# A change to a kernel

A Trainium2 kernel in Tile for eight cores. Each change is traced through the code before it is run; then its result is given, and at the end why.

## The inputs

From the reference program:

~~~python
kernel_name = 'mk_flamingo_gated_d1_seqx_r4_ab5aec'
~~~

The reference program's inputs, by name, type and shape, before any split over the cores:

~~~text
x: bfloat16 [4, 512, 512]
ctx_2048: bfloat16 [4, 1024, 512]
g_xattn: bfloat16 [1]
g_ffn: bfloat16 [1]
L0_xattn_wq: bfloat16 [512, 512]
L0_xattn_bq: bfloat16 [512]
L0_xattn_wkv: bfloat16 [1024, 512]
L0_xattn_bkv: bfloat16 [1024]
L0_xattn_wp: bfloat16 [512, 512]
L0_xattn_bp: bfloat16 [512]
L0_ffn_gate_w: bfloat16 [512, 1536]
L0_ffn_up_w: bfloat16 [512, 1536]
L0_ffn_down_w: bfloat16 [1536, 512]
L0_ffn_gate_scale: bfloat16 [1536]
L0_ffn_up_scale: bfloat16 [1536]
L0_ffn_down_scale: bfloat16 [512]
~~~

## The kernel

This version passes the check below.

~~~python
from contextlib import ExitStack
import concourse.bass as bass
from concourse import mybir
from concourse.libnrt import PhysicalAddress, get_dma_mask_from_physical
from concourse.masks import make_identity
from concourse.replica_groups import logical_to_physical_core_id
FP = mybir.dt.float32
BF = mybir.dt.bfloat16
U16 = mybir.dt.uint16
I32 = mybir.dt.int32
ACT = mybir.ActivationFunctionType
ALU = mybir.AluOpType
AX = mybir.AxisListType
PSUM = bass.MemoryType.PSUM
SUM_LO, SUM_HI = 1e-20, 1e25
MAGIC = 12582912.0
SCALE = 1.0 / (32.0 ** 0.5)
ALL8 = ("core_a", "core_b", "hbm")
BATCH = ("core_a", "core_b")
def input_shard_spec():
    return {
        "x": (BATCH, "hbm", None),
        "ctx_2048": (BATCH, "hbm", None),
        "L0_xattn_wq": ("hbm", None),
        "L0_xattn_bq": ("hbm",),
        "L0_xattn_wp": (ALL8, None),
        "L0_ffn_gate_w": (BATCH, "hbm"),
        "L0_ffn_up_w": (BATCH, "hbm"),
        "L0_ffn_down_w": (None, ALL8),
        "L0_ffn_gate_scale": ("hbm",),
        "L0_ffn_up_scale": ("hbm",),
        "L0_ffn_down_scale": (ALL8,),
    }
def _phys(arm, r):
    return logical_to_physical_core_id(arm.logical - arm.logical % 8 + r, arm.node_id_4)
def _target(arm, r):
    ph = _phys(arm, r)
    pa = PhysicalAddress.from_phys(ph, node_id=arm.node_id_4)
    return dict(
        pid=pa.pnc,
        routing_id=pa.rid,
        dma_engine_mask=get_dma_mask_from_physical(arm.pa.phys, ph),
    )
def _count(arm, src, dst):
    return bin(get_dma_mask_from_physical(_phys(arm, src), _phys(arm, dst))).count("1")
def kernel(tc, ins, outs):
    nc = tc.nc
    out = outs[0]
    V, S, G, T = nc.vector, nc.scalar, nc.gpsimd, nc.tensor
    POOL = mybir.EngineType.Pool
    with ExitStack() as st:
        sb = st.enter_context(tc.tile_pool(name="sb", bufs=1))
        wk = st.enter_context(tc.tile_pool(name="wk", bufs=2))
        pp = st.enter_context(tc.tile_pool(name="pp", bufs=4))
        ps = st.enter_context(tc.tile_pool(name="ps", bufs=1, space=PSUM))
        def s_tile():
            return ps.tile([128, 2, 512], FP, tag="s", bufs=2, name="s")
        def b_tile(dt=FP):
            return ps.tile([128, 512] if dt == FP else [128, 1024], dt, tag="b", bufs=3, name="b")
        ctx_sb = sb.tile([128, 4, 512], BF, name="ctx_sb")
        cv = ins["ctx_2048"].rearrange("a (t p) c -> p (a t) c", p=128)
        x_sb = sb.tile([128, 2, 512], BF, name="x_sb")
        xv = ins["x"].rearrange("a (t p) c -> p (a t) c", p=128)
        wq_sb = sb.tile([128, 2, 512], BF, name="wq_sb")
        wkv_sb = sb.tile([128, 4, 512], BF, name="wkv_sb", tag="wkv_sb")
        S.dma_start(out=ctx_sb[:, 0:2], in_=cv[:, 0:2])
        nc.sync.dma_start(out=x_sb[:, 0], in_=xv[:, 0])
        wqv = ins["L0_xattn_wq"].rearrange("(t p) c -> p t c", p=128)
        nc.sync.dma_start(out=wq_sb[:, 0], in_=wqv[:, 0])
        S.dma_start(out=ctx_sb[:, 2:4], in_=cv[:, 2:4])
        spid = nc.sync.partition_id()
        h256 = (spid % 2) * 256
        wkv = ins["L0_xattn_wkv"]
        bkv = ins["L0_xattn_bkv"]
        bk_sb = sb.tile([128, 2], BF, name="bk_sb")
        bq_sb = sb.tile([128, 2], BF, name="bq_sb")
        bv_b = sb.tile([128, 256], BF, name="bv_b")
        bp_b = sb.tile([128, 512], BF, name="bp_b")
        g_b = sb.tile([128, 2], BF, name="g_b")
        wp_sb = sb.tile([64, 512], BF, name="wp_sb")
        gud = sb.tile([128, 2304], BF, name="gud")
        sc_b = sb.tile([128, 1600], BF, name="sc_b")
        nc.sync.dma_start(out=wkv_sb[:, 0:2], in_=wkv[bass.ds(h256, 256), :].rearrange("(t p) c -> p t c", p=128))
        nc.sync.dma_start(out=bk_sb[:], in_=bkv[bass.ds(h256, 256)].rearrange("(t p) -> p t", p=128))
        nc.sync.dma_start(out=bq_sb[:], in_=ins["L0_xattn_bq"].rearrange("(t p) -> p t", p=128))
        nc.sync.dma_start(out=wq_sb[:, 1], in_=wqv[:, 1])
        nc.sync.dma_start(out=wkv_sb[:, 2:4], in_=wkv[bass.ds(h256 + 512, 256), :].rearrange("(t p) c -> p t c", p=128))
        nc.sync.dma_start(out=x_sb[:, 1], in_=xv[:, 1])
        nc.sync.dma_start(out=gud[:, 0:768], in_=ins["L0_ffn_gate_w"][:, :])
        nc.sync.dma_start(out=gud[:, 768:1536], in_=ins["L0_ffn_up_w"][:, :])
        nc.sync.dma_start(out=sc_b[:, 0:768], in_=ins["L0_ffn_gate_scale"][:].partition_broadcast(128))
        nc.sync.dma_start(out=sc_b[:, 768:1536], in_=ins["L0_ffn_up_scale"][:].partition_broadcast(128))
        nc.sync.dma_start(out=wp_sb[:], in_=ins["L0_xattn_wp"][:, :])
        nc.sync.dma_start(out=gud[:, 1536:2304].rearrange("p (c o) -> p c o", c=12),
                          in_=ins["L0_ffn_down_w"].rearrange("(c p) o -> p c o", p=128))
        nc.sync.dma_start(out=sc_b[:, 1536:1600], in_=ins["L0_ffn_down_scale"][:].partition_broadcast(128))
        nc.sync.dma_start(out=g_b[:, 1:2], in_=ins["g_ffn"][:].partition_broadcast(128))
        nc.sync.dma_start(out=g_b[:, 0:1], in_=ins["g_xattn"][:].partition_broadcast(128))
        nc.sync.dma_start(out=bv_b[:], in_=bkv[bass.ds(h256 + 512, 256)].partition_broadcast(128))
        nc.sync.dma_start(out=bp_b[:], in_=ins["L0_xattn_bp"][:].partition_broadcast(128))
        ms = tc.manual_schedule(engines={mybir.EngineType.PE, mybir.EngineType.Activation, mybir.EngineType.DVE})
        ms.__enter__()
        junk = sb.tile([128, 512], BF, name="junk")
        V.memset(junk[:], 1.0)
        warm = sb.tile([128, 1], FP, name="warm")
        V.memset(warm[:], 0.0)
        S.activation(warm[:], warm[:], ACT.Tanh)
        ident = sb.tile([128, 128], BF, name="ident")
        make_identity(nc, ident[:])
        ones = sb.tile([128, 1], BF, name="ones")
        V.memset(ones[:], 1.0)
        magic = sb.tile([128, 1], FP, name="magic")
        V.memset(magic[:], MAGIC)
        mhalf = sb.tile([128, 1], FP, name="mhalf")
        V.memset(mhalf[:], -0.5)
        tg = sb.tile([128, 2], FP, name="tg")
        bkf = sb.tile([128, 2], FP, name="bkf")
        bqf = sb.tile([128, 2], FP, name="bqf")
        ctxS = sb.tile([128, 4, 512], BF, name="ctxS")
        ctxR = sb.tile([128, 4, 512], BF, name="ctxR")
        xT = [sb.tile([128, 4, 128], BF, name=f"xT{t}") for t in range(2)]
        xR = [sb.tile([128, 4, 128], BF, name=f"xR{t}") for t in range(2)]
        payp = sb.tile([128, 4, 64], BF, name="payp")
        payg = sb.tile([128, 1536], BF, name="payg")
        payd = sb.tile([128, 12, 64], BF, name="payd")
        allp = sb.tile([128, 8, 256], BF, name="allp")
        allg = sb.tile([128, 8, 1536], BF, name="allg")
        alld = sb.tile([128, 8, 768], BF, name="alld")
        oS = [sb.tile([128, 256], BF, name=f"oS{t}") for t in range(2)]
        oR = [sb.tile([128, 256], BF, name=f"oR{t}") for t in range(2)]
        fin = [sb.tile([128, 512], BF, name=f"fin{t}") for t in range(2)]
        land0 = sb.tile([128, 8, 512], BF, name="land0")
        land1 = [sb.tile([128, 8, 256], BF, name=f"land1{t}") for t in range(2)]
        oS2 = [sb.tile([128, 256], BF, name=f"oS2{t}") for t in range(2)]
        oR2 = [sb.tile([128, 256], BF, name=f"oR2{t}") for t in range(2)]
        fin2 = [sb.tile([128, 512], BF, name=f"fin2{t}") for t in range(2)]
        land2 = [sb.tile([128, 8, 512], BF, name=f"land2{t}") for t in range(2)]
        bad1 = sb.tile([1, 16], FP, name="bad1")
        bad8 = sb.tile([1, 8, 16], FP, name="bad8")
        cc = st.enter_context(tc.collective(
            replica_groups=[list(range(8))],
            shared_outs=[ctxR[:], xR[0][:], xR[1][:], allp[:], allg[:], alld[:], oR[0][:], oR[1][:],
                         land0[:], land1[0][:], land1[1][:],
                         bad8[:], oR2[0][:], oR2[1][:], land2[0][:], land2[1][:]],
            sems=16,
        ))
        s_c, s_x0, s_x1, s_wp, s_wg, s_wd, s_o0, s_o1, s_f0, s_f1, s_f2, s_bad, s_p0, s_p1, s_g0, s_g1 = cc.sems
        def pair_send(dst, src, sem):
            for arm in tc.SwitchCoreId([POOL]):
                me = arm.logical % 8
                cc.remote_dma(dst[:], src[:], remote_sem=sem, **_target(arm, me ^ 1))
                cc.wait_inc(sem, _count(arm, me ^ 1, me), acquire=[dst[:]])
        def transpose4(dst, src_blocks, copier):
            n = src_blocks[0].shape[0]
            p = b_tile(BF)
            for k in range(4):
                T.transpose(p[:, k * n:(k + 1) * n], src_blocks[k], ident[:n, :n])
            copier(dst, p[:, 0:4 * n].rearrange("p (k n) -> p k n", k=4))
        def vcopy(o, i):
            V.tensor_copy(o, i)
        def acopy(o, i):
            S.activation(o, i, ACT.Copy)
        def ctx_tile(t):
            transpose4(ctxS[:, :, t * 128:(t + 1) * 128], [ctx_sb[:, t, k * 128:(k + 1) * 128] for k in range(4)], acopy)
        def ln_stats(src, tag):
            stt = wk.tile([128, 6], FP, name=f"st{tag}", tag="bnst")
            V.bn_stats(stt[:], src)
            mv = sb.tile([128, 2], FP, name=f"mv{tag}")
            V.bn_aggr(mv[:], stt[:])
            ve = sb.tile([128, 1], FP, name=f"ve{tag}")
            V.tensor_scalar(ve[:], mv[:, 1:2], 1e-5, None, op0=ALU.add)
            rstd = sb.tile([128, 1], FP, name=f"rstd{tag}")
            G.tensor_tensor(rstd[:], ve[:], mhalf[:], op=ALU.pow)
            return mv[:, 0:1], rstd
        def quant(dst, src, scl, sx, first=None, rest=None):
            rest = rest or V
            n, w = src.shape[0], src.shape[1]
            a = wk.tile([128, 512], FP, name="qa", tag="qa")
            if first is S:
                S.activation(a[:n, :w], src, ACT.Identity, bias=magic[:n], scale=scl)
            else:
                V.tensor_scalar(a[:n, :w], src, scl, MAGIC, op0=ALU.mult, op1=ALU.add)
            b = wk.tile([128, 512], FP, name="qb", tag="qb")
            rest.tensor_scalar(b[:n, :w], a[:n, :w], MAGIC + 127.0, MAGIC - 127.0, op0=ALU.min, op1=ALU.max)
            if sx is None:
                rest.tensor_scalar(dst, b[:n, :w], MAGIC, None, op0=ALU.subtract)
            else:
                rest.tensor_scalar(dst, b[:n, :w], MAGIC, sx, op0=ALU.subtract, op1=ALU.mult)
        xst = {}
        def x_stats(t):
            mean, rstd = ln_stats(x_sb[:, t], f"x{t}")
            xc = wk.tile([128, 512], FP, name="xc", tag="xc")
            V.tensor_scalar(xc[:], x_sb[:, t], mean, None, op0=ALU.subtract)
            am = sb.tile([128, 1], FP, name=f"am{t}")
            V.tensor_reduce(am[:], xc[:], axis=AX.X, op=ALU.max, apply_absolute_value=True)
            xst[t] = rstd, xc, am
        def x_quant(t):
            rstd, xc, am = xst[t]
            sx = sb.tile([128, 1], FP, name=f"sx{t}")
            V.tensor_scalar(sx[:], am[:], rstd[:], 1.0 / 127.0, op0=ALU.mult, op1=ALU.mult)
            V.tensor_scalar(sx[:], sx[:], 1e-8, None, op0=ALU.max)
            iv = sb.tile([128, 1], FP, name=f"iv{t}")
            V.reciprocal(iv[:], sx[:])
            V.tensor_scalar(iv[:], iv[:], rstd[:], None, op0=ALU.mult)
            xd = wk.tile([128, 512], BF, name="xd", tag="xd")
            quant(xd[:], xc[:], iv[:], sx[:])
            xst[t] = xd
        def x_out(t):
            transpose4(xT[t][:], [xst[t][:, k * 128:(k + 1) * 128] for k in range(4)], vcopy)
            pair_send(xR[t], xT[t], (s_x0, s_x1)[t])
        wqT = sb.tile([128, 4, 256], BF, name="wqT")
        wqs, wqi, wqd = [], [], []
        def wq_stats(j):
            am = sb.tile([128, 1], FP, name=f"wam{j}")
            V.tensor_reduce(am[:], wq_sb[:, j], axis=AX.X, op=ALU.max, apply_absolute_value=True)
            sw = sb.tile([128, 1], FP, name=f"wqs{j}")
            V.tensor_scalar(sw[:], am[:], 1.0 / 127.0, 1e-8, op0=ALU.mult, op1=ALU.max)
            iv = sb.tile([128, 1], FP, name=f"wiv{j}")
            V.reciprocal(iv[:], sw[:])
            wqs.append(sw)
            wqi.append(iv)
        def wq_quant(j, rest):
            wd = sb.tile([128, 512], BF, name=f"wd{j}")
            quant(wd[:], wq_sb[:, j], wqi[j][:], None, S, rest)
            wqd.append(wd)
        def wq_out(j):
            transpose4(wqT[:, :, j * 128:(j + 1) * 128], [wqd[j][:, k * 128:(k + 1) * 128] for k in range(4)], vcopy)
        wkvT = sb.tile([128, 4, 512], BF, name="wkvT")
        def wkv_tile(t, copier):
            transpose4(wkvT[:, :, t * 128:(t + 1) * 128], [wkv_sb[:, t, k * 128:(k + 1) * 128] for k in range(4)], copier)
        kT = [sb.tile([128, 1024], BF, name=f"kT{j}") for j in range(2)]
        qT = [sb.tile([128, 4, 128], BF, name=f"qT{j}") for j in range(2)]
        vS = sb.tile([128, 8, 8, 33], BF, name="vS")
        G.memset(vS[:, :, :, 32:33], 1.0)
        def ctx_rhs(half, k):
            return (ctxS, ctxR)[half][:, k, :]
        def k_proj(j, half, act):
            p = b_tile()
            for k in range(4):
                T.matmul(p[:], wkvT[:, k, j * 128:(j + 1) * 128], ctx_rhs(half, k), start=(k == 0), stop=(k == 3))
            o = kT[j][:, half * 512:(half + 1) * 512]
            if act:
                S.activation(o, p[:], ACT.Identity, bias=bkf[:, j:j + 1])
            else:
                V.tensor_scalar(o, p[:], bkf[:, j:j + 1], None, op0=ALU.add)
        def q_proj(j, slot):
            src = (xT[0], xR[0], xR[1], xT[1])[slot]
            p = b_tile()
            for k in range(4):
                T.matmul(p[:, 0:128], wqT[:, k, j * 128:(j + 1) * 128], src[:, k, :], start=(k == 0), stop=(k == 3))
            V.tensor_scalar(qT[j][:, slot, :], p[:, 0:128], wqs[j][:], bqf[:, j:j + 1], op0=ALU.mult, op1=ALU.add)
        def v_proj(kp, act):
            p = b_tile()
            for i in range(2):
                half, kk = kp // 2, (kp % 2) * 2 + i
                for k in range(4):
                    T.matmul(p[:, i * 256:(i + 1) * 256], ctx_rhs(half, k)[:, kk * 128:(kk + 1) * 128], wkvT[:, k, 256:512],
                             start=(k == 0), stop=(k == 3))
            o = vS[:, 2 * kp:2 * kp + 2, :, 0:32]
            i = p[:].rearrange("p (c h d) -> p c h d", c=2, h=8)
            if act:
                S.activation(o, i, ACT.Copy)
            else:
                V.tensor_copy(o, i)
        def prep_exp():
            eb = sb.tile([128, 2304], U16, name="eb")
            em = eb[:].bitcast(BF)
            for lo, hi in ((0, 1536), (1536, 2304)):
                V.tensor_scalar(eb[:, lo:hi], gud[:, lo:hi].bitcast(U16), 0x7F80, None, op0=ALU.bitwise_and)
                V.tensor_scalar(em[:, lo:hi], em[:, lo:hi], 2.0 ** -6, 1.5 * 2.0 ** 20, op0=ALU.max, op1=ALU.mult)
                yield
            xst["em"] = em
        def round_e4m3(E, lo, hi):
            em = xst["em"]
            t1 = wk.tile([128, 768], FP, name="t1", tag="t1")
            E.tensor_tensor(t1[:], gud[:, lo:hi], em[:, lo:hi], op=ALU.add)
            t2 = wk.tile([128, 768], FP, name="t2", tag="t2")
            E.tensor_tensor(t2[:], t1[:], em[:, lo:hi], op=ALU.subtract)
            return t2
        def bcast(dst, src, sem):
            inc = cc.remote_dma_broadcast_einops(dst[:], src, remote_sem=sem, repeat="R p f -> S p R f")
            cc.wait_inc(sem, inc, acquire=[dst[:]])
        def prep_gate_up():
            for E, lo in ((V, 0), (G, 768)):
                t2 = round_e4m3(E, lo, lo + 768)
                E.tensor_tensor(payg[:, lo:lo + 768], t2[:], sc_b[:, lo:lo + 768], op=ALU.mult)
            bcast(allg, payg[:], s_wg)
        def prep_down():
            t2 = round_e4m3(G, 1536, 2304)
            ds2 = sb.tile([128, 64], FP, name="ds2")
            V.tensor_scalar(ds2[:], sc_b[:, 1536:1600], tg[:, 1:2], 0.5, op0=ALU.mult, op1=ALU.mult)
            G.tensor_tensor(payd[:], t2[:].rearrange("p (k i) -> p k i", k=12),
                            ds2[:].unsqueeze(1).broadcast_to([128, 12, 64]), op=ALU.mult)
            bcast(alld, payd[:].rearrange("p k i -> p (k i)"), s_wd)
        def prep_wp():
            am = sb.tile([64, 1], FP, name="wpam")
            V.tensor_reduce(am[:], wp_sb[:], axis=AX.X, op=ALU.max, apply_absolute_value=True)
            sw = sb.tile([64, 1], FP, name="wps")
            V.tensor_scalar(sw[:], am[:], 1.0 / 127.0, 1e-8, op0=ALU.mult, op1=ALU.max)
            iv = sb.tile([64, 1], FP, name="wpiv")
            V.reciprocal(iv[:], sw[:])
            wd = wk.tile([128, 512], BF, name="wd", tag="xd")
            quant(wd[:64], wp_sb[:], iv[:], sw[:])
            yield 0
            transpose4(payp[:], [wd[:64, k * 128:(k + 1) * 128] for k in range(4)], vcopy)
            bcast(allp, payp[:].rearrange("p k n -> p (k n)"), s_wp)
            yield 256
        def gate_w(k, c, base):
            o = base + (c % 6) * 128
            return allg[:, 2 * k + c // 6, o:o + 128]
        def down_w(c, r0, r1):
            return alld[:, r0:r1, c * 64:(c + 1) * 64]
        tiles = [(sl, hp, half) for sl in range(4) for half in range(2) for hp in range(4)]
        s_of, p_of, o_of = {}, {}, {}
        def qk(n):
            sl, hp, half = tiles[n]
            j, r0 = hp // 2, (hp % 2) * 64
            s = s_tile()
            for kk in range(4):
                for hh in range(2):
                    r = r0 + 32 * hh
                    T.matmul(s[:, hh, kk * 128:(kk + 1) * 128],
                             kT[j][r:r + 32, half * 512 + kk * 128: half * 512 + (kk + 1) * 128],
                             qT[j][r:r + 32, sl, :], start=True, stop=True, tile_position=(r, 0))
            s_of[n] = s
        def ex(n):
            p = pp.tile([128, 2, 512], BF, name="p", tag="p")
            S.activation(p[:], s_of.pop(n)[:], ACT.Exp, scale=SCALE)
            p_of[n] = p
        def o_tile():
            return ps.tile([128, 512], FP, tag="o", bufs=1, name="o")
        def o_view(t):
            return t[:, 0:264].rearrange("p (h d) -> p h d", h=8)
        def dummy(t, cols, start=False):
            while cols > 0:
                T.matmul(t[:, 384:512], junk[:, 0:128], junk[:, 128:256], start=start, stop=True, skip_group_check=True)
                cols -= 128
        def scale_rows(dst, op, rc):
            t = wk.tile([128, 256], FP, name="on", tag="on")
            V.tensor_tensor(t[:].rearrange("p (h d) -> p h d", h=8), op[:, :, 0:32],
                            rc[:].unsqueeze(2).broadcast_to([128, 8, 32]), op=ALU.mult)
            V.tensor_tensor(dst, t[:], bv_b[:], op=ALU.add)
        def pv(n):
            sl, hp, half = tiles[n]
            if n % 8 == 0:
                o_of[sl] = o_tile()
            op, p = o_view(o_of[sl]), p_of.pop(n)
            for hh in range(2):
                for kk in range(4):
                    hd = hp * 2 + hh
                    T.matmul(op[:, hd, :], p[:, hh, kk * 128:(kk + 1) * 128], vS[:, half * 4 + kk, hd, :],
                             start=(n % 8 == 0 and hh == 0 and kk == 0), stop=(half == 1 and kk == 3), skip_group_check=True)
        sums = sb.tile([128, 4, 8], FP, name="sums")
        def check_sums():
            ok = sb.tile([128, 32], FP, name="ok")
            fl = sums[:].rearrange("p s h -> p (s h)")
            V.tensor_scalar(ok[:], fl, SUM_LO, None, op0=ALU.is_ge)
            V.scalar_tensor_tensor(ok[:], fl, SUM_HI, ok[:], op0=ALU.is_le, op1=ALU.mult)
            okm = sb.tile([128, 1], FP, name="okm")
            V.tensor_reduce(okm[:], ok[:], axis=AX.X, op=ALU.min)
            bad = sb.tile([128, 1], BF, name="bad")
            V.tensor_scalar(bad[:], okm[:], -1.0, 1.0, op0=ALU.mult, op1=ALU.add)
            pc = o_tile()
            T.matmul(pc[0:1, 0:1], bad[:], ones[:], start=True, stop=True)
            V.memset(bad1[:], 0.0)
            V.tensor_copy(bad1[:, 0:1], pc[0:1, 0:1])
            inc = cc.remote_dma_broadcast_einops(bad8[:], bad1[:], remote_sem=s_bad, repeat="R p f -> S p R f")
            cc.wait_inc(s_bad, inc, acquire=[bad8[:]])
            nbad = sb.tile([1, 1], I32, name="nbad")
            tot = sb.tile([1, 1], FP, name="tot")
            V.tensor_reduce(tot[:], bad8[:], axis=AX.XY, op=ALU.add)
            V.tensor_copy(nbad[:], tot[:])
            return nbad
        def norm(sl, dst):
            op = o_view(o_of[sl])
            V.tensor_copy(sums[:, sl, :], op[:, :, 32])
            rc = wk.tile([128, 8], FP, name="rc", tag="rc")
            V.reciprocal(rc[:], sums[:, sl, :])
            scale_rows(dst, op, rc)
        wr = {}
        def wp_rel():
            gp = G.partition_id()
            wpr = wr[0] = sb.tile([128, 4, 512], BF, name="wpr", tag="wkv_sb")
            hh = (gp % 2) * 128
            src = allp
            for i in range(2):
                for e in range(2):
                    off = (hh + e * 64) if i == 0 else (128 - hh + e * 64)
                    G.tensor_copy(wpr[:, 2 * i + e, :].rearrange("p (r o) -> p r o", r=8), src[:, :, bass.ds(off, 64)])
        def block(t, own, other, dst, tail, v=""):
            am2 = sb.tile([128, 2], FP, name=f"oam2{v or t}")
            V.tensor_reduce(am2[:, 1:2], other[:], axis=AX.X, op=ALU.max, apply_absolute_value=True)
            V.tensor_reduce(am2[:, 0:1], own[:], axis=AX.X, op=ALU.max, apply_absolute_value=True)
            so = sb.tile([128, 1], FP, name=f"so{v or t}")
            V.tensor_tensor(so[:], am2[:, 0:1], am2[:, 1:2], op=ALU.max)
            V.tensor_scalar(so[:], so[:], 1.0 / 127.0, 1e-8, op0=ALU.mult, op1=ALU.max)
            iv = sb.tile([128, 1], FP, name=f"oiv{v or t}")
            V.reciprocal(iv[:], so[:])
            oq = wk.tile([128, 512], BF, name="oq", tag="xd")
            quant(oq[:, 0:256], own[:], iv[:], None)
            quant(oq[:, 256:512], other[:], iv[:], None)
            V.tensor_scalar(so[:], so[:], tg[:, 0:1], None, op0=ALU.mult)
            for _ in range(3):
                yield 0
            oT = sb.tile([128, 4, 128], BF, name=f"oT{v or t}", tag=f"oT{0 if v else t}")
            transpose4(oT[:], [oq[:, k * 128:(k + 1) * 128] for k in range(4)], vcopy)
            yield 512
            yield 0
            p = b_tile()
            for k in range(4):
                T.matmul(p[:], oT[:, k, :], wr[0][:, k, :], start=(k == 0), stop=(k == 3))
                if k == 1:
                    yield 1024
            x1 = sb.tile([128, 512], FP, name=f"x1{v or t}", tag=f"x1{0 if v else t}")
            V.scalar_tensor_tensor(x1[:], p[:], so[:], xb[t][:], op0=ALU.mult, op1=ALU.add)
            mean, rstd = ln_stats(x1[:], f"f{v or t}")
            xn = wk.tile([128, 512], BF, name="xn", tag="xd")
            V.tensor_scalar(xn[:], x1[:], mean, rstd[:], op0=ALU.subtract, op1=ALU.mult)
            yield 1024
            for _ in range(3):
                yield 0
            xnT = sb.tile([128, 4, 128], BF, name=f"xnT{v or t}", tag=f"xnT{0 if v else t}")
            transpose4(xnT[:], [xn[:, k * 128:(k + 1) * 128] for k in range(4)], vcopy)
            yield 512
            yield 0
            fu = sb.tile([128, 12, 128], BF, name=f"fu{v or t}", tag=f"fu{0 if v else t}")
            def act(g, gp, up):
                th = wk.tile([128, 512], FP, name="th", tag="qa")
                S.activation(th[:], gp, ACT.Tanh, scale=0.5)
                tt = wk.tile([128, 512], FP, name="tt", tag="qb")
                V.scalar_tensor_tensor(tt[:], th[:], 1.0, gp, op0=ALU.add, op1=ALU.mult)
                V.tensor_tensor(fu[:, g * 4:(g + 1) * 4, :].rearrange("p c n -> p (c n)"), up, tt[:], op=ALU.mult)
            for g in range(3):
                if tail:
                    s = s_tile()
                    pw = (s[:, 0, :], s[:, 1, :])
                else:
                    pw = (b_tile()[:], b_tile()[:])
                for w, base in ((0, 0), (1, 768)):
                    for c4 in range(4):
                        for k in range(4):
                            T.matmul(pw[w][:, c4 * 128:(c4 + 1) * 128], gate_w(k, g * 4 + c4, base), xnT[:, k, :],
                                     start=(k == 0), stop=(k == 3))
                        if w and c4 == 3:
                            act(g, *pw)
                        yield 512
            p = b_tile()
            nh = 2 if tail else 1
            for h in range(nh):
                cols = slice(h * 512 // nh, (h + 1) * 512 // nh)
                for c in range(12):
                    T.matmul(p[:, cols], fu[:, c, :], down_w(c, h * 8 // nh, (h + 1) * 8 // nh), start=(c == 0), stop=(c == 11))
                    if c < 11:
                        yield 512 // nh
                V.tensor_tensor(dst[:, cols], p[:, cols], x1[:, cols], op=ALU.add)
                yield 1
        def final_send(land, src, sem):
            for arm in tc.SwitchCoreId([POOL]):
                me = arm.logical % 8
                cc.remote_dma(land[:, me, :], src, remote_sem=sem, **_target(arm, 0))
                if me == 0:
                    cc.wait_inc(sem, sum(_count(arm, r, 0) for r in range(8)), acquire=[land[:]])
        def store(land, t, cols):
            with tc.If(spid == 0):
                for hb in range(2):
                    nc.sync.dma_start(out=out.rearrange("b (h q p) c -> q h p b c", h=2, q=2)[t, hb][:, :, cols],
                                      in_=land[:].rearrange("p (b h) c -> h p b c", h=2)[hb])
        own0 = sb.tile([128, 256], BF, name="own0")
        own1 = sb.tile([128, 256], BF, name="own1")
        xb = []
        def run(gens, budget):
            done = 0
            while gens and done < budget:
                c = next(gens[0], None)
                if c is None:
                    gens.pop(0)
                elif c == 0:
                    break
                else:
                    done += c
            return done
        wt = o_tile()
        dummy(wt, 1920, True)
        ctx_tile(0)
        ctx_tile(1)
        x_stats(0)
        wq_stats(0)
        ctx_tile(2)
        ctx_tile(3)
        pair_send(ctxR, ctxS, s_c)
        wq_quant(0, G)
        wkv_tile(0, acopy)
        x_quant(0)
        V.tensor_copy(bkf[:], bk_sb[:])
        V.tensor_copy(bqf[:], bq_sb[:])
        dummy(wt, 512, True)
        k_proj(0, 0, True)
        wkv_tile(1, acopy)
        k_proj(1, 0, True)
        wq_out(0)
        x_out(0)
        dummy(wt, 256, True)
        q_proj(0, 0)
        wq_stats(1)
        wq_quant(1, V)
        qk(0)
        qk(1)
        wkv_tile(2, vcopy)
        wkv_tile(3, vcopy)
        wq_out(1)
        q_proj(1, 0)
        def late_consts():
            S.activation(tg[:], g_b[:], ACT.Tanh)
            for t in range(2):
                b = sb.tile([128, 512], FP, name=f"xb{t}")
                V.scalar_tensor_tensor(b[:], bp_b[:], tg[:, 0:1], x_sb[:, t], op0=ALU.mult, op1=ALU.add)
                xb.append(b)
        def rest():
            yield from prep_wp()
            late_consts()
            prep_down()
            x_stats(1)
            yield 0
            x_quant(1)
            yield 0
            yield 0
            yield 0
            x_out(1)
            yield 512
            for slot in (3, 2):
                for j in range(2):
                    q_proj(j, slot)
                    yield 512
        def first(n):
            if n == 0:
                v_proj(0, False)
            elif n == 1:
                k_proj(0, 1, True)
                v_proj(1, False)
            elif n == 2:
                k_proj(1, 1, True)
                for _ in prep_exp():
                    pass
            elif n == 3:
                v_proj(2, False)
            elif n == 4:
                v_proj(3, False)
            elif n == 5:
                q_proj(0, 1)
                q_proj(1, 1)
                prep_gate_up()
        gens = [rest()]
        for n in range(34):
            if n < 32:
                ex(n)
            if n + 2 < 32:
                qk(n + 2)
            m = n - 2
            if n < 6:
                first(n)
            if m >= 0:
                pv(m)
                if m == 7:
                    norm(0, own0[:])
                if m == 15:
                    norm(1, oS[0][:])
                    pair_send(oR[0], oS[0], s_o0)
                    wp_rel()
                if m == 18:
                    gens.append(block(0, own0, oR[0], fin[0], False))
                if m == 23:
                    norm(2, oS[1][:])
                    pair_send(oR[1], oS[1], s_o1)
                done = run(gens, 1024) if n > 5 else 1024
                if done < 512 and m % 8 != 7:
                    dummy(o_of[tiles[m][0]], 512 - done)
        norm(3, own1[:])
        wt = o_tile()
        last = [block(1, own1, oR[1], fin[1], True)]
        step = 0
        while last:
            c = next(last[0], None)
            if c is None:
                break
            if c == 0:
                if gens:
                    run(gens, 2048)
                else:
                    dummy(wt, 768, True)
            if not gens and not step:
                step = 1
                final_send(land0, fin[0][:], s_f0)
                nbad = check_sums()
                wt = o_tile()
            if c == 1 and step == 1:
                step = 2
                final_send(land1[0], fin[1][:, 0:256], s_f1)
        store(land0, 0, slice(0, 512))
        final_send(land1[1], fin[1][:, 256:512], s_f2)
        store(land1[0], 1, slice(0, 256))
        store(land1[1], 1, slice(256, 512))
        ms.__exit__(None, None, None)
        def exact(sl, dst):
            op = o_view(o_tile())
            for hd in range(8):
                j, r = hd // 4, (hd % 4) * 32
                s = s_tile()
                for half in range(2):
                    T.matmul(s[:, half, :], qT[j][r:r + 32, sl, :], kT[j][r:r + 32, half * 512:(half + 1) * 512],
                             start=True, stop=True, tile_position=(r, 0))
                mx = wk.tile([128, 1], FP, name="mx", tag="mx")
                V.tensor_reduce(mx[:], s[:], axis=AX.XY, op=ALU.max)
                V.tensor_scalar(mx[:], mx[:], -SCALE, None, op0=ALU.mult)
                p = pp.tile([128, 2, 512], BF, name="p", tag="p")
                S.activation(p[:], s[:], ACT.Exp, bias=mx[:], scale=SCALE)
                tp = b_tile(BF)
                for kc in range(8):
                    T.transpose(tp[:, kc * 128:(kc + 1) * 128], p[:, kc // 4, (kc % 4) * 128:(kc % 4 + 1) * 128], ident[:])
                pT = pp.tile([128, 8, 128], BF, name="pT", tag="p")
                V.tensor_copy(pT[:].rearrange("p k q -> p (k q)"), tp[:])
                for kc in range(8):
                    T.matmul(op[:, hd, :], pT[:, kc, :], vS[:, kc, hd, :], start=(kc == 0 and hd == 0), stop=(kc == 7),
                             skip_group_check=True)
            rc = wk.tile([128, 8], FP, name="rc", tag="rc")
            V.reciprocal(rc[:], op[:, :, 32])
            scale_rows(dst, op, rc)
        flag = nc.values_load(nbad[0:1, 0:1], min_val=0, max_val=1024)
        with tc.If(flag > 0):
            exact(1, oS2[0][:])
            pair_send(oR2[0], oS2[0], s_p0)
            exact(2, oS2[1][:])
            pair_send(oR2[1], oS2[1], s_p1)
            exact(0, own0[:])
            exact(3, own1[:])
            for t, own, sem in ((0, own0, s_g0), (1, own1, s_g1)):
                for _ in block(t, own, oR2[t], fin2[t], True, "x"):
                    pass
                final_send(land2[t], fin2[t][:], sem)
                store(land2[t], t, slice(0, 512))
~~~

## The check

Each version is built for the chip and then run in the instruction-level simulator with its race detector on. The run must end, and the outputs must be finite and agree with the reference within bounds. A version can fail by a data race, a semaphore race, a deadlock, NaN or inf, wrong values, a read of memory that it has not written, or a refusal by the build. The simulator fills memory that was never written with NaN and refuses most reads of bytes that still belong to an earlier tile. Tile gives a tile its slot at its first write; tiles of one tag take their slots in the order in which the code first writes them, while other ready work may be reordered; a deadlock over slots is found when the kernel is built.

## Change 1, to the kernel above

~~~diff
--- before.py
+++ after.py
@@ -332,9 +332,9 @@
         def o_view(t):
             return t[:, 0:264].rearrange("p (h d) -> p h d", h=8)
         def dummy(t, cols, start=False):
-            while cols > 0:
-                T.matmul(t[:, 384:512], junk[:, 0:128], junk[:, 128:256], start=start, stop=True, skip_group_check=True)
-                cols -= 128
+            w = 512 if start else 128
+            for _ in range(cols // w):
+                T.matmul(t[:, 512 - w:512], junk[:, 0:128], junk[:, 0:w], start=start, stop=True, skip_group_check=True)
         def scale_rows(dst, op, rc):
             t = wk.tile([128, 256], FP, name="on", tag="on")
             V.tensor_tensor(t[:].rearrange("p (h d) -> p h d", h=8), op[:, :, 0:32],
@@ -480,31 +480,32 @@
                     done += c
             return done
         wt = o_tile()
-        dummy(wt, 1920, True)
+        dummy(wt, 3072, True)
         ctx_tile(0)
         ctx_tile(1)
         x_stats(0)
         wq_stats(0)
+        dummy(wt, 512, True)
         ctx_tile(2)
         ctx_tile(3)
         pair_send(ctxR, ctxS, s_c)
-        wq_quant(0, G)
-        wkv_tile(0, acopy)
         x_quant(0)
         V.tensor_copy(bkf[:], bk_sb[:])
         V.tensor_copy(bqf[:], bq_sb[:])
+        dummy(wt, 1024, True)
+        wkv_tile(0, acopy)
+        wq_quant(0, V)
+        k_proj(0, 0, True)
         dummy(wt, 512, True)
-        k_proj(0, 0, True)
         wkv_tile(1, acopy)
+        x_out(0)
+        wq_out(0)
         k_proj(1, 0, True)
-        wq_out(0)
-        x_out(0)
-        dummy(wt, 256, True)
         q_proj(0, 0)
+        qk(0)
+        qk(1)
         wq_stats(1)
         wq_quant(1, V)
-        qk(0)
-        qk(1)
         wkv_tile(2, vcopy)
         wkv_tile(3, vcopy)
         wq_out(1)
~~~

### Trace

1. The diff, hunk by hunk.
- `dummy`: width `w` is 512 with `start=True` and 128 otherwise. The output is `t[:, 512 - w:512]`, the moving operand is `junk[:, 0:w]`, and the trip count is `cols // w`. It touches the "o" PSUM tag (`bufs=1`) and `junk`.
- Start-up dummies: 1920 becomes 3072; a 512 is added before `ctx_tile(2)`, and a 1024 before `wkv_tile(0)`; the 256 goes away; a 512 now follows `k_proj(0, 0, True)`.
- `wq_quant(0, G)` becomes `wq_quant(0, V)` and moves after `x_quant(0)` and `wkv_tile(0, acopy)`. Tags "qa" and "qb" are touched.
- `x_out(0)` and `wq_out(0)` swap and move before `k_proj(1, 0, True)`. Tag "b" and semaphore `s_x0` are touched.
- `qk(0)` and `qk(1)` move before `wq_stats(1)` and `wq_quant(1, V)`. Tag "s" is touched.

2. Operand shapes of the wide dummy. With `start=True`, `t[:, 0:512]` is 512 fp32, or 2048 bytes. The Trainium skill's PSUM page limits one matmul output to one 2 KiB bank, and the "o" tile is `[128, 512]` fp32, exactly one bank. The stationary operand stays `junk[:, 0:128]`; the moving one is `junk[:, 0:512]`. Contraction is 128 on both. This is legal.

3. Are columns 256 to 511 of `junk` written? The tile is `[128, 512]` and `V.memset(junk[:], 1.0)` fills all of it ahead of the first dummy. Each product is 128.0, so the result is finite. That line closes the read.

4. Trip counts. 3072 gives 6, 1024 gives 2, 512 gives 1, and the tail's `dummy(wt, 768, True)` gives 1 where the old loop gave 6. Could a zero count matter? In the main loop, `512 - done` with `done` 0 gives 4, with 256 gives 2, and with 1 gives 511 // 128 = 3 where the old loop gave 4. No instruction consumes a dummy's output, so the count affects timing only. A `wt` that is never written merely takes no slot.

5. Does the wide dummy now overwrite live attention columns 0:264? Every `start=True` call names `wt`. The calls on `o_of[tiles[m][0]]` omit `start`, so `w` is 128 and they touch 384:512 as before, clear of `o_view`'s 0:264. They do not clear bits either. `pv` at `n % 8 == 0` opens the bank with `start=True`, which clears the bank's written bits. The later per-head matmuls then overwrite on clear bits, so 128.0 values left by the start-up `wt` do not enter sums.

6. The "o" slot, with one buffer. The start-up `wt` is last written by the 512 after `k_proj(0, 0)`; `o_of[0]` is first written by `pv(0)`, at loop trip 2. In the tail, the first `wt` is created after `norm(3, own1[:])`. If a pause of the last block finds `gens` empty, it writes that tile, and the same trip runs `check_sums()`, whose `pc = o_tile()` follows on PE. `pc` is read by `V.tensor_copy(bad1[:, 0:1], pc[0:1, 0:1])`, then `wt = o_tile()` makes a new tile for later dummies. No old `wt` is written after `pc`. `norm(3, ...)` reads the last attention tile before any of these can take the slot. Tile's release dependence on the reader separates the PE write from the VectorE read, so there is no bank conflict here.

7. `x_quant(0)` now precedes `wq_quant(0, V)`. Its inputs come from `xst[0]` set by `x_stats(0)`, with `rstd` produced by GpSimd from `ve` and `mhalf`. `wq_quant(0, V)` reads `wqi[0]`, appended by `wq_stats(0)` earlier. `wqd` still receives index 0 first and `wqs` still gets index 0 then 1, so list indices match.

8. Slots "qa" and "qb" with two buffers. The first three users are now x tile 0, wq tile 0, wq tile 1. The first is written by `V.tensor_scalar`, the second by `S.activation(a..., bias=magic[:n], scale=scl)`, the third by ScalarE into the first slot. Could ScalarE wait on something behind it? Releasing the first slot needs VectorE's clamp in `x_quant(0)`, which needs VectorE statistics and GpSimd's `rstd`. None needs a later ScalarE instruction. VectorE's clamp of wq 0 needs the ScalarE activation, which itself needs `iv` from `wq_stats(0)` and `magic`, both earlier on VectorE. The inputs are fp32 SBUF with immediates, the same kind that `wq_quant(1, V)` uses, and legal for VectorE.

9. PE order and the three "b" slots. The sequence is ctx 0, 1, 2, 3, wkv 0, `k_proj(0,0)`, wkv 1, x, wq 0, `k_proj(1,0)`, `q_proj(0,0)`. The wkv 1 tile takes the slot of ctx 2 after three further tiles, and so on: each wait is on a copy three tiles back, by ScalarE (ctx, wkv, k) or VectorE (x, wq, q). Test x: its transposes need `xd`, which VectorE finishes before wq 0's clamp. Test wq 0: its transposes need `wd`, written by VectorE before the copy of `xT[0]`. VectorE's copy of x needs PE's x transposes, which precede. Test `k_proj(1,0)`: it needs `wkvT` columns 128:256 from `wkv_tile(1, acopy)`, which precedes. Every wait among PE, ScalarE and VectorE points backwards in one trace order, so these queues form no cycle.

10. `k_proj(0, 0, True)` reads `bkf[:, 0:1]`. `V.tensor_copy(bkf[:], bk_sb[:])` still comes earlier, and `bqf` comes before `q_proj(0, 0)`. `ctxS` is complete after `ctx_tile(3)`. These close.

11. The early `qk` pair. `tiles[0]` is (0, 0, 0) and `tiles[1]` is (0, 1, 0), so `j = hp // 2` is 0 in both, with rows from 0 and 64. They read `kT[0]` columns 0:512, written by `k_proj(0, 0, True)`, and `qT[0][:, 0]`, written by `q_proj(0, 0)` directly before. `q_proj(0, 0)` reads `xT[0]` and `wqT` columns 0:128, written by `x_out(0)` and `wq_out(0)`. `qk(2)` is the first with j = 1; it runs in trip 0, after `q_proj(1, 0)` and `k_proj(1, 0, True)`. The two "s" tiles are the two slots, drained by `ex(0)` and `ex(1)`. `qk(2)` follows `ex(0)` in code, so it does not block that release.

12. GpSimd and the pair exchange. `wq_quant(0, G)` leaves, removing a Pool user whose result fed PE. In this start-up stretch Pool now has `rstd`, the context send and the x send. Could a blocked `wait_inc(s_c, ...)` hold back `rstd` in a cycle? The peer's context send needs `ctxS`: ScalarE copies of PE transposes with `ident`, ordered before every `xd` consumer on PE. So the peer's send does not need its own `rstd`, and the wait ends even if it were issued first. The `x_out(0)` send uses `s_x0`, distinct from `s_c`, with an unchanged count and `acquire=[dst[:]]`. `xR[0]` is read at n = 5 by `q_proj(0, 1)`, after that acquire. No semaphore is reused.

13. Weighing. No added buffer grows memory, the changed engine computes the same clamp and subtraction, and every moved reader has its writer before it. The riskiest new access is the 512-wide write over a whole "o" bank; it closes on `start=True` being used only with `wt`, and on `pv`'s opening `start`. The forecast is a pass, with remaining doubt in Tile's placement of Pool work.

Verdict before the run: it passes the check (chance of passing: 91 in 100).

### Result

The version passed the check.

## Why change 1 passed

A near version read memory that it had not written, or went out of bounds:

~~~text
concourse.bass_interp.WorkerFailure: Worker process crashed during simulation: 1 (exit code 1), 2 (exit code 1), 3 (exit code 1), 4 (exit code 1), 5 (exit code 1), 6 (exit code 1), 7 (exit code 1), 8 (exit code 1)
Worker 1 raised RuntimeError: Attempt to read data for sbuf tensor bkf_160 (id: 25) accessed memory that's uninitialized
(The other workers' errors are in this exception's `raised`, and on stderr.)
~~~

From that version to this one:

~~~diff
--- before.py
+++ after.py
@@ -491,4 +491,6 @@
         pair_send(ctxR, ctxS, s_c)
         x_quant(0)
+        V.tensor_copy(bkf[:], bk_sb[:])
+        V.tensor_copy(bqf[:], bq_sb[:])
         dummy(wt, 1024, True)
         wkv_tile(0, acopy)
@@ -499,6 +501,4 @@
         x_out(0)
         wq_out(0)
-        V.tensor_copy(bkf[:], bk_sb[:])
-        V.tensor_copy(bqf[:], bq_sb[:])
         k_proj(1, 0, True)
         q_proj(0, 0)
~~~

The easiest place to break was the bias copy. `k_proj(0, 0, True)` evicts its PSUM tile through `S.activation(o, p[:], ACT.Identity, bias=bkf[:, j:j + 1])`, and the change reorders nearly everything around that call. `V.tensor_copy(bkf[:], bk_sb[:])` stands after `x_quant(0)` and before `k_proj(0, 0, True)`, so Tile sees the write first and makes ScalarE wait for VectorE. `bqf` is likewise filled before `q_proj(0, 0)`.

The near version moves both copies below `wq_out(0)`, just ahead of `k_proj(1, 0, True)`. By then `k_proj(0, 0, True)` has already been traced. Its read of `bkf` has no earlier writer to depend on, and the copy traced later can only be held behind that read. Hence the message that tensor `bkf_160` "accessed memory that's uninitialized". `bqf` would still have come before its first reader there. The deciding rule comes from the code and the message: in straight code, Tile itself adds a dependence on a producer only if the producer is traced before the reader.

The widened dummy is safe too: `start=True` goes only with `wt`, `junk` is filled over 512 columns, and 512 fp32 values fill one 2 KiB bank.

On a chip. No chip run of this version is shown, and a pass in the simulator leaves that open.

The trace in hindsight. The forecast was right. Step 10 decided it: `bkf` and `bqf` are written before their first readers, the very point the near version breaks for `bkf`. Step 13 ranks the wide dummy as riskiest instead; the near run shows the bias order mattered at least as much.

Step 4's counts are right when recounted. Step 9 has one false detail: "The wkv 1 tile takes the slot of ctx 2". With three "b" slots, the tile three back from wkv 1 is ctx 3, and the tile that follows ctx 2 by three is that of `k_proj(0, 0, True)`. Both ctx tiles are drained by earlier ScalarE copies, so the step's conclusion stands.

Step 12 supposes the context wait "issued first" might hold Pool; by default `cc.wait_inc` executes nothing, so that doubt closes more simply. The pass settles the remaining doubt about Pool placement for the checker.

To carry over. When start-up calls are reordered under Tile, check for each moved call that every small constant it reads, such as a bias column, is still written earlier in the code than its first reader.
